# A change to a kernel

A Trainium2 kernel in Tile. Each change is traced through the code before it is run; then its result is given, and at the end why.

## The inputs

From the reference program:

~~~python
kernel_name = 'mk_sandwich_d1_jaxref_r4_d6f964'
~~~

The reference program's inputs, by name, type and shape:

~~~text
L0_attn_x: float32 [4, 1024, 256]
L0_attn_ln1_g: float32 [256]
L0_attn_ln1_b: float32 [256]
L0_attn_wq: float32 [256, 256]
L0_attn_wk: float32 [256, 256]
L0_attn_wv: float32 [256, 256]
L0_attn_wo: float32 [256, 256]
L0_attn_bo: float32 [256]
L0_attn_ln2_g: float32 [256]
L0_attn_ln2_b: float32 [256]
L0_attn_w_ff1: float32 [256, 1024]
L0_attn_b_ff1: float32 [1024]
L0_attn_w_ff2: float32 [1024, 256]
L0_attn_b_ff2: float32 [256]
L0_attn_w_d: float32 [256, 256]
L0_attn_b_d: float32 [256]
L0_ffn_norm_w: float32 [256]
L0_ffn_w1: float32 [1024, 256]
L0_ffn_w3: float32 [1024, 256]
L0_ffn_w2: float32 [256, 1024]
L0_ffn_gate_w: float32 [8, 256]
L0_ffn_a1: float32 [8, 16, 256]
L0_ffn_b1: float32 [8, 1024, 16]
L0_ffn_a3: float32 [8, 16, 256]
L0_ffn_b3: float32 [8, 1024, 16]
L0_ffn_a2: float32 [8, 16, 1024]
L0_ffn_b2: float32 [8, 256, 16]
~~~

## The kernel

This version passes the check below. Lines that stand in the diff are not repeated here, as marked.

~~~python
from contextlib import ExitStack
import concourse.bass as bass
import concourse.tile as tile
from concourse import mybir
from concourse.masks import make_identity
from concourse._compat import with_exitstack
F32 = mybir.dt.float32
U32 = mybir.dt.uint32
AF = mybir.ActivationFunctionType
ALU = mybir.AluOpType
AX = mybir.AxisListType
P = 128
D = 256
DC = D // P
HEADS, DH = 4, 64
FF = 1024
FC = FF // P
E, R = 8, 16
SCALING = 2.0
QK_SCALE = DH ** -0.25
NB, NTOK = 4, 1024
TB = 4
BLK = TB * P
BPB = NTOK // BLK
NBLK = NB * BPB
V_LN1G, V_LN1B, V_LN2G, V_LN2B, V_BFF2, V_NORM, V_BFF1 = 0, 2, 4, 6, 8, 10, 12
@with_exitstack
def sandwich_kernel(
    ctx: ExitStack,
    tc: tile.TileContext,
    x: bass.AP,
    vecs: bass.AP,
    wqv: bass.AP,
    wk: bass.AP,
    wo: bass.AP,
    bo: bass.AP,
    wff1: bass.AP,
    wff2: bass.AP,
    wd: bass.AP,
    bd: bass.AP,
    a13: bass.AP,
    gate: bass.AP,
    w1: bass.AP,
    w3: bass.AP,
    b1: bass.AP,
    b3: bass.AP,
    a2: bass.AP,
    w2: bass.AP,
    b2: bass.AP,
    out: bass.AP,
):
    nc = tc.nc
    PSUM = bass.MemoryType.PSUM
    wp = ctx.enter_context(tc.tile_pool(name="wp", bufs=1))
    sm = ctx.enter_context(tc.tile_pool(name="sm", bufs=2))
    xp = ctx.enter_context(tc.tile_pool(name="xp", bufs=4))
    bp = ctx.enter_context(tc.tile_pool(name="bp", bufs=1))
    big = ctx.enter_context(tc.tile_pool(name="big", bufs=2))
    qp = ctx.enter_context(tc.tile_pool(name="qp", bufs=2))
    mp1 = ctx.enter_context(tc.tile_pool(name="mp1", bufs=1))
    mp2 = ctx.enter_context(tc.tile_pool(name="mp2", bufs=2))
    ps = ctx.enter_context(tc.tile_pool(name="ps", bufs=2, space=PSUM))
    phh = ctx.enter_context(tc.tile_pool(name="phh", bufs=2, space=PSUM))
    pyy = ctx.enter_context(tc.tile_pool(name="pyy", bufs=1, space=PSUM))
    ident = wp.tile([P, P], F32, tag="ident", name="ident")
    make_identity(nc, ident)
    ones = wp.tile([P, P], F32, tag="ones", name="ones")
    nc.gpsimd.memset(ones, 1.0)
    neghalf = wp.tile([P, 2 * TB], F32, tag="neghalf", name="neghalf")
    nc.gpsimd.memset(neghalf, -0.5)
# ... lines 71 to 77 stand in the diff
        nc.gpsimd.memset(t, 0.0)
        cbds.append(t)
    xts = {}
    def tokens(ap, i):
        return ap[i * BLK : (i + 1) * BLK, :].rearrange("(p t) d -> p t d", t=TB)
    def load_x(i):
        xt = xp.tile([P, TB, D], F32, tag="x", name=f"x_{i}")
        nc.sync.dma_start(out=xt, in_=tokens(x, i))
        xts[i] = xt
    def load_w(eng, src, shape, name, pattern=None, **kw):
        t = wp.tile(shape, F32, tag=name, name=name)
        eng.dma_start(out=t, in_=src.rearrange(pattern, **kw) if pattern else src)
        return t
    load_x(0)
    vec = load_w(nc.scalar, vecs, [P, 20], "vec")
    wqv_s = load_w(nc.scalar, wqv, [P, DC, 2 * D], "wqv_s", "(c p) f -> p c f", p=P)
    load_x(1)
    wk_s = load_w(nc.scalar, wk, [P, DC, D], "wk_s", "(c p) f -> p c f", p=P)
    wo_s = load_w(nc.scalar, wo, [P, DC, D], "wo_s", "(c p) f -> p c f", p=P)
    bo_s = load_w(nc.scalar, bo.partition_broadcast(P), [P, D], "bo_s")
    wff2_s = mp1.tile([P, FC, D], F32, tag="actA", name="wff2_s")
    nc.sync.dma_start(out=wff2_s, in_=wff2.rearrange("(c p) f -> p c f", p=P))
    wd_s = load_w(nc.sync, wd, [P, DC, D], "wd_s", "(c p) f -> p c f", p=P)
    bd_s = load_w(nc.sync, bd.partition_broadcast(P), [P, D], "bd_s")
    wff1_s = load_w(nc.sync, wff1, [P, DC, FF], "wff1_s", "(c p) f -> p c f", p=P)
    a13_s = load_w(nc.sync, a13, [P, DC, D], "a13_s", "(c p) f -> p c f", p=P)
    gate_s = load_w(nc.sync, gate, [P, DC, E], "gate_s", "(c p) f -> p c f", p=P)
    w1_s = load_w(nc.sync, w1, [P, DC, FF], "w1_s", "(c p) f -> p c f", p=P)
    b1_s = load_w(nc.sync, b1, [P, FF], "b1_s")
    w3_s = load_w(nc.sync, w3, [P, DC, FF], "w3_s", "(c p) f -> p c f", p=P)
    b3_s = load_w(nc.sync, b3, [P, FF], "b3_s")
# ... lines 109 to 121 stand in the diff
    def flip(out_, in_):
        pe[0] += 2 * P
# ... lines 124 to 143 stand in the diff
        nc.vector.tensor_scalar(a[:, 0, :], mv[:, :, 1], eps, None, ALU.add)
        nc.vector.reciprocal(q, a[:, 0, :])
        nc.vector.tensor_tensor(q, q, mv[:, :, 1], ALU.mult)
        nc.vector.tensor_scalar(a[:, 1, :], q, eps2, None, ALU.add)
# ... lines 148 to 168 stand in the diff
    def prepare_attn():
        bv = small([P, DC], "bv", "bv", 1)
        pv = psum("pv")
        for v in range(DC):
            for c in range(DC):
# ... lines 174 to 187 stand in the diff
        for c in range(DC):
            for h in range(2):
                pt = psum(f"pwt_{c}_{h}")
# ... lines 191 to 197 stand in the diff
                for c in range(DC):
                    mm(pw[:, k * D : (k + 1) * D], wff2T[:, c, (f + k) * P : (f + k + 1) * P],
                       wd_s[:, c, :], c == 0, c == DC - 1)
# ... lines 201 to 215 stand in the diff
            for c in range(DC):
# ... lines 217 to 241 stand in the diff
            hT = blk([P, DC, BLK], "hT", f"hT_{i}")
            def to_h(c, pt):
                nc.scalar.activation(
                    hT[:, c, :], pt, AF.Identity, bias=vcol(V_LN1B, c), scale=vcol(V_LN1G, c)
                )
            yield from transposed(z_t[:, h * TB : (h + 1) * TB, :], f"h{i}", to_h)
            q_t = blk([P, TB, D], f"q{h}", f"q_{i}")
            q_ts.append(q_t)
            for jj in range(0, TB, 2):
                pq = psum(f"pq_{i}_{jj}")
                for j in (jj, jj + 1):
                    for c in range(DC):
                        mm(pq[:, (j - jj) * D : (j - jj + 1) * D], hT[:, c, j * P : (j + 1) * P],
                           wqv_s[:, c, 0:D], c == 0, c == DC - 1)
                q4 = pq.rearrange("p (h d) -> p h d", d=DH)
                qmax = small([P, 2 * HEADS], "qmax", f"qmax_{i}_{jj}")
                nc.vector.tensor_reduce(qmax, q4, AX.X, ALU.max)
                nc.vector.tensor_tensor(
# ... lines 260 to 265 stand in the diff
                for cc in range(DC):
# ... lines 267 to 302 stand in the diff
            for jj in range(0, TB, 2):
                pt = psum(f"pkt_{b}_{h}_{jj}")
                for j in (jj, jj + 1):
                    for c in range(DC):
# ... lines 307 to 324 stand in the diff
                mm(pctx[:, c * P : (c + 1) * P], wqv_s[:, cc, D + c * P : D + (c + 1) * P],
                   zk[:, cc, c * P : (c + 1) * P], cc == 0, cc == DC - 1)
        for c in range(DC):
            for o in (0, DH):
# ... lines 329 to 354 stand in the diff
                for c in range(DC):
                    mm(pa[:, (j - jj) * D : (j - jj + 1) * D], qT[:, c, j * P : (j + 1) * P],
                       mix[:, c, :], c == 0, c == DC - 1)
            nc.vector.tensor_tensor(
# ... lines 359 to 373 stand in the diff
        yield lambda: i - 1 in fed if i else once.done
        gs = [big.tile([P, FC // 2, BLK], F32, tag="big", name=f"g_{i}_{h}") for h in range(2)]
        for f in range(FC):
            pf = psum(f"pf_{i}_{f}")
            for c in range(DC):
                mm(pf, wff1_s[:, c, f * P : (f + 1) * P], h2T[:, c, :], c == 0, c == DC - 1)
# ... lines 380 to 394 stand in the diff
            for c in range(DC):
                mm(py[:, D : 2 * D], h2T[:, c, js], wd_s[:, c, :], c == 0, c == DC - 1)
            for f in range(FC):
                mm(py[:, 0:D], gs[f // 4][:, f % 4, js], wff2d_s[:, f, :], f == 0, f == FC - 1)
            nc.vector.scalar_tensor_tensor(
# ... lines 400 to 422 stand in the diff
            nc.scalar.activation(tT[:, c, :], pt, AF.Copy, scale=vcol(V_NORM, c))
        yield from transposed(t, f"t{i}", to_t)
        turned.add(i)
        pl = psum(f"pl_{i}")
        for j in range(TB):
            for c in range(DC):
                mm(pl[:, j * E : (j + 1) * E], tT[:, c, j * P : (j + 1) * P], gate_s[:, c, :],
# ... lines 430 to 458 stand in the diff
            for j in range(TB):
# ... lines 460 to 475 stand in the diff
            for c in range(DC):
                mm(pu, a13_s[:, c, a * P : (a + 1) * P], tT[:, c, :], c == 0, c == DC - 1)
# ... lines 478 to 490 stand in the diff
        def banks(n):
            return [phh.tile([P, BLK], F32, tag=f"ph{a}", name=f"ph{a}_{i}_{n}") for a in range(2)]
        def base(f):
            ph = banks(f)
            for a, (w, bw) in enumerate(wbs):
                for c in range(DC):
                    mm(ph[a], w[:, c, f * P : (f + 1) * P], tT[:, c, :], c == 0, False)
            return ph
        def inner(f, k, ph):
            for a, (w, bw) in enumerate(wbs):
                mm(ph[a], bw[:, f * P : (f + 1) * P], us[a][:, k, :], False, True,
# ... lines 502 to 526 stand in the diff
        po = banks("o")
        def share(j):
            return po[j // 2][:, j % 2 * D : (j % 2 + 1) * D]
        def up(j, f):
            mm(share(j), halves[f // 4][:, f % 4, j * P : (j + 1) * P], w2_s[:, f, :],
               j % 2 == 0 and f == 0, False, skip_group_check=True)
        def finish(jj):
            for j in (jj, jj + 1):
                mm(share(j), ym[0][:, j * P : (j + 1) * P], b2_s, False, j % 2 == 1, skip_group_check=True)
# ... lines 536 to 541 stand in the diff
            a = small([P, TB], "rsa", f"rsa_o_{i}_{jj}", 4)
            r = small([P, TB], "rs", f"rs_o_{i}_{jj}", 4)
# ... lines 544 to 599 stand in the diff
            h = next(self.steps, None)
            took = now() - began
            self.left -= took
            if h is None:
                self.done, self.left = True, 0.0
# ... lines 605 to 615 stand in the diff
            for b in range(NB)
        ]
# ... lines 618 to 659 stand in the diff
    import concourse.bacc as _bacc
    import concourse.tile as _tile
    from concourse import mybir as _mybir
    from concourse.bass_utils import run_bass_kernel_spmd as _run
    g = {n[3:]: _np.asarray(v) for n, v in inputs.items()}
    shape = g["attn_x"].shape
    laid = {
        "x": g["attn_x"].reshape(NB * NTOK, D),
        "vecs": _np.concatenate([g[n].reshape(-1, P).T for n in _VECS], axis=1),
        "wqv": _np.concatenate([g["attn_wq"], g["attn_wv"]], axis=1),
        "wk": g["attn_wk"],
        "wo": g["attn_wo"],
        "bo": g["attn_bo"],
        "wff1": g["attn_w_ff1"],
        "wff2": g["attn_w_ff2"],
        "wd": g["attn_w_d"],
        "bd": g["attn_b_d"],
        "a13": _np.concatenate([g["ffn_a1"].reshape(E * R, D), g["ffn_a3"].reshape(E * R, D)], axis=0).T,
        "gate": g["ffn_gate_w"].T,
        "w1": g["ffn_w1"].T,
        "w3": g["ffn_w3"].T,
        "b1": g["ffn_b1"].transpose(0, 2, 1).reshape(E * R, FF),
        "b3": g["ffn_b3"].transpose(0, 2, 1).reshape(E * R, FF),
        "a2": g["ffn_a2"].reshape(E * R, FF).T,
        "w2": g["ffn_w2"].T,
        "b2": g["ffn_b2"].transpose(0, 2, 1).reshape(E * R, D),
    }
    nc = _bacc.Bacc("TRN2", target_bir_lowering=False, num_devices=1)
    arrays, args = {}, []
    for name, a in laid.items():
        a = _np.ascontiguousarray(a)
        arrays[f"in_{name}_dram"] = a
        args.append(nc.dram_tensor(f"in_{name}_dram", a.shape, _mybir.dt.from_np(a.dtype), kind="ExternalInput").ap())
    args.append(nc.dram_tensor("out_0_dram", (NB * NTOK, D), F32, kind="ExternalOutput").ap())
    with _tile.TileContext(nc) as tc:
        sandwich_kernel(tc, *args)
    r = _run(nc, [arrays], core_ids=[0])
    return r.results[0]["out_0_dram"].reshape(shape)
~~~

## The check

Each version is built for the chip and then run in the instruction-level simulator with its race detector on. The run must end, and the outputs must be finite and agree with the reference within bounds. A version can fail by a data race, a semaphore race, a deadlock, NaN or inf, wrong values, a read of memory that it has not written, or a refusal by the build. The simulator fills memory that was never written with NaN and refuses most reads of bytes that still belong to an earlier tile. Tile gives a tile its slot at its first write; tiles of one tag take their slots in the order in which the code first writes them, while other ready work may be reordered; a deadlock over slots is found when the kernel is built.

## Change 1, to the kernel above

~~~diff
--- before.py
+++ after.py
@@ -71,7 +71,7 @@
     eidx = wp.tile([P, E, R], F32, tag="eidx", name="eidx")
     for e in range(E):
         nc.gpsimd.memset(eidx[:, e, :], float(e))
-    eidx_f = eidx.rearrange("p e r -> p (e r)")
+    eidx_b = eidx.rearrange("p e r -> p (e r)").unsqueeze(1).to_broadcast([P, TB, P])
     cbds = []
     for c in range(DC):
         t = wp.tile([P, P], F32, tag=f"cbd{c}", name=f"cbd{c}")
@@ -109,13 +109,33 @@
     a2_s = load_w(nc.sync, a2, [P, FC, P], "a2_s", "(c p) f -> p c f", p=P)
     w2_s = load_w(nc.sync, w2, [P, FC, D], "w2_s", "(c p) f -> p c f", p=P)
     b2_s = load_w(nc.sync, b2, [P, D], "b2_s")
+    free = {"V": 0.0, "A": 0.0, "G": 0.0}
+    pe, idle = [0.0], [0.0]
+    slots, last = [0.0, 0.0], [0]
+    def now():
+        return pe[0] / 2400.0 + idle[0]
+    def plan(engine, cost, after):
+        free[engine] = max(free[engine], now(), after) + cost
+        return free[engine] + 0.1
+    def V(cost, after=0.0):
+        return plan("V", cost, after)
+    def A(cost, after=0.0):
+        return plan("A", cost, after)
+    def G(cost, after=0.0):
+        return plan("G", cost, after)
+    def calm():
+        return free["V"] - 0.5
     def psum(name):
+        last[0] = slots.index(min(slots))
+        slots[last[0]] = 1e9
         return ps.tile([P, BLK], F32, tag="ps", name=name)
+    def read_out(end, slot=None):
+        slots[last[0] if slot is None else slot] = end
+        return end
     def blk(shape, tag, name):
         return bp.tile(shape, F32, tag=tag, name=name)
     def small(shape, tag, name, bufs=None):
         return sm.tile(shape, F32, tag=tag, name=name, **({"bufs": bufs} if bufs else {}))
-    pe = [0.0]
     def mm(out_, lhsT, rhs, start, stop, **kw):
         pe[0] += 4 * max(rhs.shape[-1], 64)
         nc.tensor.matmul(out_, lhsT=lhsT, rhs=rhs, start=start, stop=stop, **kw)
@@ -124,20 +144,22 @@
         nc.tensor.transpose(out_, in_, ident)
     def vcol(v, c):
         return vec[:, v + c : v + c + 1]
-    def stats(t, name, bufs=2):
-        st = small([P, TB, 6], "st", f"st_{name}")
-        mv = small([P, TB, 2], "mv" if bufs == 2 else "mvl", f"mv_{name}", bufs)
-        for j in range(TB):
+    def tiles(name, bufs=2):
+        return (small([P, TB, 6], "st", f"st_{name}"),
+                small([P, TB, 2], "mv" if bufs == 2 else "mvl", f"mv_{name}", bufs))
+    def stats(t, st, mv, js, after=0.0):
+        for j in js:
             nc.vector.bn_stats(out=st[:, j, :], in_=t[:, j, :])
             nc.vector.bn_aggr(out=mv[:, j, :], in_=st[:, j, :])
-        return mv
-    def rsqrt(mv, eps, name):
+            end = V(0.57, after)
+        return end
+    def rsqrt(mv, eps, name, after=0.0):
         a = small([P, TB], "rsa", f"rsa_{name}", 4)
         r = small([P, TB], "rs", f"rs_{name}", 4)
         nc.vector.tensor_scalar(a, mv[:, :, 1], eps, None, ALU.add)
         nc.gpsimd.tensor_tensor(r, a, neghalf[:, 0:TB], ALU.pow)
-        return a, r
-    def rsqrt2(mv, eps, eps2, name, tag):
+        return a, r, G(1.0, V(0.15, after))
+    def rsqrt2(mv, eps, eps2, name, tag, after=0.0):
         a = small([P, 2, TB], "r2a", f"r2a_{name}", 4)
         q = small([P, TB], "r2q", f"r2q_{name}", 4)
         r = small([P, 2, TB], tag, f"r2_{name}", 6)
@@ -148,21 +170,35 @@
         nc.gpsimd.tensor_tensor(
             r.rearrange("p a t -> p (a t)"), a.rearrange("p a t -> p (a t)"), neghalf, ALU.pow
         )
-        nc.vector.tensor_tensor(r[:, 1, :], r[:, 1, :], r[:, 0, :], ALU.mult)
-        return r
-    def normalize(dst, src, mv, r):
-        for j in range(TB):
-            nc.vector.tensor_scalar(
-                dst[:, j, :], src[:, j, :], mv[:, j, 0:1], r[:, j : j + 1],
-                ALU.subtract, ALU.mult,
-            )
+        return r, G(1.0, V(0.6, after))
+    def less_mean(mv, r, name):
+        m = small([P, TB], "lm", f"lm_{name}", 4)
+        nc.vector.scalar_tensor_tensor(m, mv[:, :, 0], -1.0, r, ALU.mult, ALU.mult)
+        return m, V(0.15)
+    def normalize(dst, src, mv, r, lm, lm_end, who):
+        ends = []
+        for j, w in enumerate(who):
+            if w == "V":
+                nc.vector.tensor_scalar(
+                    dst[:, j, :], src[:, j, :], mv[:, j, 0:1], r[:, j : j + 1],
+                    ALU.subtract, ALU.mult,
+                )
+                ends.append(V(0.41))
+            else:
+                nc.scalar.activation(
+                    dst[:, j, :], src[:, j, :], AF.Identity, bias=lm[:, j : j + 1],
+                    scale=r[:, j : j + 1],
+                )
+                ends.append(A(0.4, lm_end))
+        return max(ends)
     def transposed(src, name, evacuate):
         for c in range(DC):
             pt = psum(f"pt_{name}_{c}")
             for j in range(TB):
                 flip(pt[:, j * P : (j + 1) * P], src[:, j, c * P : (c + 1) * P])
             evacuate(c, pt)
-            yield 1.2 * c
+            end = read_out(A(0.6, now() + 0.2))
+            yield end if c == DC - 1 else 0.0
     wff2d_s = wp.tile([P, FC, D], F32, tag="wff2d", name="wff2d")
     bff1_s = wp.tile([P, FC], F32, tag="bff1", name="bff1")
     cs_s = wp.tile([P, D], F32, tag="cs", name="cs")
@@ -174,14 +210,18 @@
                 mm(pv[:, v : v + 1], wqv_s[:, c, D + v * P : D + (v + 1) * P], vcol(V_LN1B, c),
                    c == 0, c == DC - 1)
         nc.vector.tensor_copy(bv, pv[:, 0:DC])
+        yield read_out(V(0.15, now() + 0.2))
         pw = psum("pw")
         for v in range(DC):
             mm(pw[:, 0:D], bv[:, v : v + 1].to_broadcast([P, P]), wo_s[:, v, :], v == 0, v == DC - 1)
         nc.vector.tensor_tensor(bo_s, bo_s, pw[:, 0:D], ALU.add)
+        nc.vector.tensor_scalar(bo_s, bo_s, 1.0 / HEADS, None, ALU.mult)
+        read_out(V(0.8, now() + 0.2))
         for c in range(DC):
             nc.vector.tensor_scalar(
                 wqv_s[:, c, D : 2 * D], wqv_s[:, c, D : 2 * D], vcol(V_LN1G, c), None, ALU.mult
             )
+            V(0.41)
         yield 0.0
     def prepare_ff():
         wff2T = mp1.tile([P, DC, FF], F32, tag="actB", name="wff2T")
@@ -191,7 +231,8 @@
                 for j in range(4):
                     flip(pt[:, j * P : (j + 1) * P], wff2_s[:, h * 4 + j, c * P : (c + 1) * P])
                 nc.scalar.copy(wff2T[:, c, h * BLK : (h + 1) * BLK], pt)
-                yield 0.5
+                e = read_out(A(0.6, now() + 0.2))
+                yield e if c + h == 2 else 0.0
         for f in range(0, FC, 2):
             pw = psum(f"pwd_{f}")
             for k in range(2):
@@ -201,15 +242,18 @@
             nc.vector.tensor_copy(
                 wff2d_s[:, f : f + 2, :].rearrange("p f d -> p (f d)"), pw
             )
+            read_out(V(0.6, now() + 0.2))
             yield (lambda: 0 in asked) if f == 2 else 0.0
         pw = psum("pbd")
         for c in range(DC):
             mm(pw[:, 0:D], vcol(V_BFF2, c).to_broadcast([P, P]), wd_s[:, c, :], c == 0, c == DC - 1)
         nc.vector.tensor_tensor(bd_s, bd_s, pw[:, 0:D], ALU.add)
+        read_out(V(0.4, now() + 0.2))
         pw = psum("pcs")
         for c in range(DC):
             mm(pw[:, 0:D], ones, wd_s[:, c, :], c == 0, c == DC - 1)
         nc.vector.tensor_copy(cs_s, pw[:, 0:D])
+        read_out(V(0.4, now() + 0.2))
         yield 0.0
         pw = psum("pbf")
         for f in range(FC):
@@ -217,25 +261,38 @@
                 mm(pw[:, f : f + 1], wff1_s[:, c, f * P : (f + 1) * P], vcol(V_LN2B, c),
                    c == 0, c == DC - 1)
         nc.vector.tensor_tensor(bff1_s, vec[:, V_BFF1 : V_BFF1 + FC], pw[:, 0:FC], ALU.add)
+        read_out(V(0.15, now() + 0.2))
         for c in range(DC):
             nc.vector.tensor_scalar(
                 wff1_s[:, c, :], wff1_s[:, c, :], vcol(V_LN2G, c), None, ALU.mult
             )
+            V(1.2)
         yield 0.0
     qTs, norms, mixes, asked = {}, {}, {}, set()
     def front(b):
         z_t = big.tile([P, BPB * TB, D], F32, tag="big", name=f"z_{b}")
         k_t = big.tile([P, DC, NTOK], F32, tag="big", name=f"k_{b}")
         kmax = small([P, DC, BPB], "kmax", f"kmax_{b}")
+        rs = []
         for h in range(BPB):
             i = b * BPB + h
             if i not in xts:
                 load_x(i)
-            mv = stats(xts[i], f"x{i}", 5)
-            r = rsqrt2(mv, 1e-5, 1e-5, f"x{i}", "r2x")
+            st, mv = tiles(f"x{i}", 5)
+            for js in ((0, 1), (2, 3)):
+                stats(xts[i], st, mv, js)
+                yield calm()
+            rs.append((mv, *rsqrt2(mv, 1e-5, 1e-5, f"x{i}", "r2x")))
+        for h in range(BPB):
+            i = b * BPB + h
+            mv, r, end = rs[h]
+            yield end
+            rr = small([P, TB], "rr", f"rr_x{i}")
+            nc.vector.tensor_tensor(rr, r[:, 0, :], r[:, 1, :], ALU.mult)
+            lm, e = less_mean(mv, rr, f"z{i}")
             norms[i] = (mv, r)
-            normalize(z_t[:, h * TB : (h + 1) * TB, :], xts[i], mv, r[:, 1, :])
-        yield 9.0
+            zs = normalize(z_t[:, h * TB : (h + 1) * TB, :], xts[i], mv, rr, lm, e, "VVAA")
+        yield zs
         q_ts = []
         for h in range(BPB):
             i = b * BPB + h
@@ -260,6 +317,7 @@
                     q_t[:, jj : jj + 2, :].rearrange("p t (h d) -> p (t h) d", h=HEADS), q4,
                     qmax.unsqueeze(2).to_broadcast([P, 2 * HEADS, DH]), ALU.subtract,
                 )
+                qs = read_out(V(1.37, now() + 0.2))
                 yield 0.0
             for c in range(DC):
                 pk = psum(f"pk_{i}_{c}")
@@ -267,36 +325,45 @@
                     mm(pk, wk_s[:, cc, c * P : (c + 1) * P], hT[:, cc, :], cc == 0, cc == DC - 1)
                 nc.vector.tensor_reduce(kmax[:, c, h : h + 1], pk, AX.X, ALU.max)
                 nc.scalar.copy(k_t[:, c, h * BLK : (h + 1) * BLK], pk)
+                read_out(max(V(0.7, now() + 0.2), A(0.6, now() + 0.2)))
                 yield 0.0
             qf = q_t.rearrange("p t d -> p (t d)")
             nc.scalar.activation(qf, qf, AF.Exp, scale=QK_SCALE)
-            q16 = q_t.rearrange("p t (h d) -> p (t h) d", h=HEADS)
+            qe = A(1.2, qs)
+            if h == 0:
+                later = qe
+        asked.add(b)
+        kbias = small([P, DC], "kbias", f"kbias_{b}")
+        nc.vector.tensor_reduce(kbias, kmax, AX.X, ALU.max)
+        nc.vector.tensor_scalar(kbias, kbias, -QK_SCALE, None, ALU.mult)
+        kb = V(0.4)
+        ksum = small([P, DC], "ksum", f"ksum_{b}")
+        for c in range(DC):
+            nc.scalar.activation(
+                k_t[:, c, :], k_t[:, c, :], AF.Exp, bias=kbias[:, c : c + 1],
+                scale=QK_SCALE, accum_out=ksum[:, c : c + 1],
+            )
+            ke = A(1.2, kb)
+        for h in range(BPB):
+            i = b * BPB + h
+            yield max(later, calm()) if h == 0 else max(qe, calm())
+            q16 = q_ts[h].rearrange("p t (h d) -> p (t h) d", h=HEADS)
             qsum = small([P, TB * HEADS], "qsum", f"qsum_{i}")
             nc.vector.tensor_reduce(qsum, q16, AX.X, ALU.add)
             nc.vector.reciprocal(qsum, qsum)
             nc.vector.tensor_tensor(
                 q16, q16, qsum.unsqueeze(2).to_broadcast([P, TB * HEADS, DH]), ALU.mult
             )
-        asked.add(b)
-        yield 1.5
-        kbias = small([P, DC], "kbias", f"kbias_{b}")
-        nc.vector.tensor_reduce(kbias, kmax, AX.X, ALU.max)
-        nc.vector.tensor_scalar(kbias, kbias, -QK_SCALE, None, ALU.mult)
-        ksum = small([P, DC], "ksum", f"ksum_{b}")
-        for c in range(DC):
-            nc.scalar.activation(
-                k_t[:, c, :], k_t[:, c, :], AF.Exp, bias=kbias[:, c : c + 1],
-                scale=QK_SCALE, accum_out=ksum[:, c : c + 1],
-            )
-        nc.vector.reciprocal(ksum, ksum)
-        for h in range(BPB):
-            i = b * BPB + h
+            yield V(2.6)
             qT = qp.tile([P, DC, BLK], F32, tag="qT", name=f"qT_{i}")
             qTs[i] = qT
             def to_q(c, pt):
                 nc.scalar.copy(qT[:, c, :], pt)
-            for _ in transposed(q_ts[h], f"q{i}", to_q):
-                yield 3.0 if h == 0 else 0.0
+            for end in transposed(q_ts[h], f"q{i}", to_q):
+                yield 0.0
+        nc.vector.reciprocal(ksum, ksum)
+        V(0.15)
+        yield ke
         kts = []
         for h in range(BPB):
             kt = blk([P, TB, D], ("hT", "q0")[h], f"kt_{b}_{h}")
@@ -307,18 +374,22 @@
                         flip(pt[:, (j - jj) * D + c * P : (j - jj) * D + (c + 1) * P],
                              k_t[:, c, h * BLK + j * P : h * BLK + (j + 1) * P])
                 nc.scalar.copy(kt[:, jj : jj + 2, :].rearrange("p t d -> p (t d)"), pt)
-                yield 0.5
+                end = read_out(A(0.6, now() + 0.2))
+                yield 0.0
             kts.append(kt)
+        yield end
         zk = mix = mp1.tile([P, DC, D], F32, tag="mix", name=f"mix_{b}")
         for c in range(DC):
             pz = psum(f"pz_{b}_{c}")
+            slot = last[0]
             for n in range(BPB * TB):
                 mm(pz[:, 0:D], z_t[:, n, c * P : (c + 1) * P], kts[n // TB][:, n % TB, :],
                    n == 0, n == BPB * TB - 1)
                 if n % TB == TB - 1 and n < BPB * TB - 1:
                     yield 0.0
             nc.vector.tensor_copy(zk[:, c, :], pz[:, 0:D])
-            yield 1.0 * c
+            end = read_out(V(0.35, now() + 0.2), slot)
+            yield end if c else 0.0
         pctx = psum(f"pctx_{b}")
         for c in range(DC):
             for cc in range(DC):
@@ -329,26 +400,27 @@
                 nc.vector.tensor_copy(
                     cbds[c][o : o + DH, o : o + DH], pctx[o : o + DH, c * P + o : c * P + o + DH]
                 )
-        yield 1.6
+        yield read_out(V(0.9, now() + 0.2))
         pmix = psum(f"pmix_{b}")
         for c in range(DC):
             mm(pmix[:, c * D : (c + 1) * D], cbds[c], wo_s[:, c, :], True, True)
         for c in range(DC):
-            nc.vector.tensor_scalar(
-                mix[:, c, :], pmix[:, c * D : (c + 1) * D], ksum[:, c : c + 1], None, ALU.mult
-            )
+            nc.vector.scalar_tensor_tensor(
+                mix[:, c, :], pmix[:, c * D : (c + 1) * D], ksum[:, c : c + 1], bo_s,
+                ALU.mult, ALU.add,
+            )
+        end = read_out(V(0.9, now() + 0.2))
         mixes[b] = mix
-        yield 1.8
-    begun, fed, turned, ys = set(), set(), set(), {}
+        yield end
+    begun, fed, turned = set(), set(), set()
     def middle(i):
         xt, qT, mix = xts[i], qTs[i], mixes[i // BPB]
         mv, r = norms[i]
         x1 = blk([P, TB, D], "q1" if i == 1 else "x1", f"x1_{i}")
-        normalize(x1, xt, mv, r[:, 0, :])
-        nc.gpsimd.tensor_tensor(
-            x1, x1, bo_s.unsqueeze(1).to_broadcast([P, TB, D]), ALU.add
-        )
-        yield 0.0
+        lm, e = less_mean(mv, r[:, 0, :], f"x{i}")
+        x1e = normalize(x1, xt, mv, r[:, 0, :], lm, e, "AAAA")
+        yield x1e - 1.5
+        st, mv = tiles(f"x1_{i}")
         for jj in range(0, TB, 2):
             pa = psum(f"pa_{i}_{jj}")
             for j in (jj, jj + 1):
@@ -359,15 +431,20 @@
                 x1[:, jj : jj + 2, :].rearrange("p t d -> p (t d)"), pa,
                 x1[:, jj : jj + 2, :].rearrange("p t d -> p (t d)"), ALU.add,
             )
-            yield 8.0 * (jj > 0)
-        mv = stats(x1, f"x1_{i}")
-        a, r = rsqrt(mv, 1e-5, f"x1_{i}")
+            e = read_out(V(0.69, now() + 0.2))
+            e = stats(x1, st, mv, (jj, jj + 1), e)
+            yield 0.0
+        a, r, e = rsqrt(mv, 1e-5, f"x1_{i}")
+        yield e
         std = small([P, TB], "std", f"std_{i}")
         nc.vector.tensor_tensor(std, a, r, ALU.mult)
-        normalize(x1, x1, mv, r)
+        V(0.15)
+        lm, e = less_mean(mv, r, f"x1_{i}")
+        x1e = normalize(x1, x1, mv, r, lm, e, "VVAA")
         h2T = blk([P, DC, BLK], "h2T", f"h2T_{i}")
         def to_h2(c, pt):
             nc.scalar.copy(h2T[:, c, :], pt)
+        yield x1e
         yield lambda: i != 1 or 0 in fed
         yield from transposed(x1, f"h2_{i}", to_h2)
         begun.add(i)
@@ -380,15 +457,18 @@
             nc.scalar.activation(
                 gs[f // 4][:, f % 4, :], pf, AF.Gelu_apprx_tanh, bias=bff1_s[:, f : f + 1]
             )
-            yield 0.8 * (f == FC - 1)
-        yield lambda: i == 0 or i - 1 in turned
-        y = blk([P, TB, D], "y", f"y_{i}")
-        for j in range(TB):
-            nc.vector.scalar_tensor_tensor(
-                y[:, j, :], cs_s, mv[:, j, 0:1], bd_s, ALU.mult, ALU.add
-            )
-        yst = small([P, TB, 6], "st", f"st_y_{i}")
-        ymv = small([P, TB, 2], "mv", f"mv_y_{i}")
+            end = read_out(A(0.7, now() + 0.2))
+            if f == 3:
+                yield lambda: i == 0 or i - 1 in turned
+                y = blk([P, TB, D], "y", f"y_{i}")
+            if f > 3:
+                nc.vector.scalar_tensor_tensor(
+                    y[:, f - 4, :], cs_s, mv[:, f - 4, 0:1], bd_s, ALU.mult, ALU.add
+                )
+                V(0.55)
+            yield 0.0
+        yield end
+        st, mv = tiles(f"y_{i}")
         for j in range(TB):
             js = slice(j * P, (j + 1) * P)
             py = psum(f"py_{i}_{j}")
@@ -400,23 +480,34 @@
                 y[:, j, :], py[:, D : 2 * D], std[:, j : j + 1], y[:, j, :], ALU.mult, ALU.add
             )
             nc.vector.tensor_tensor(y[:, j, :], y[:, j, :], py[:, 0:D], ALU.add)
-            nc.vector.bn_stats(out=yst[:, j, :], in_=y[:, j, :])
-            nc.vector.bn_aggr(out=ymv[:, j, :], in_=yst[:, j, :])
+            read_out(V(0.9, now() + 0.2))
+            stats(y, st, mv, (j,))
             if j < TB - 1:
                 yield 0.0
         fed.add(i)
-        a, r = rsqrt(ymv, 1e-5, f"y_{i}")
-        normalize(y, y, ymv, r)
-        nc.vector.tensor_tensor(xt, xt, y, ALU.add)
-        ys[i] = y
+        a, r, e = rsqrt(mv, 1e-5, f"y_{i}")
+        yield e
+        lm, e = less_mean(mv, r, f"y_{i}")
+        e = normalize(y, y, mv, r, lm, e, "VVAA")
+        yield e - 0.4
+        st, mv = tiles(f"x3_{i}")
+        for jj in range(0, TB, 2):
+            nc.vector.tensor_tensor(
+                xt[:, jj : jj + 2, :], xt[:, jj : jj + 2, :], y[:, jj : jj + 2, :], ALU.add
+            )
+            V(0.65, e)
+            stats(xt, st, mv, (jj, jj + 1))
+            yield calm()
+        r, e = rsqrt2(mv, 1e-5, 1e-6, f"x3_{i}", "r2t")
+        yield e
+        rr = small([P, TB], "rr", f"rr_x3_{i}")
+        nc.vector.tensor_tensor(rr, r[:, 0, :], r[:, 1, :], ALU.mult)
+        V(0.15)
+        lm, e = less_mean(mv, rr, f"x3_{i}")
+        yield normalize(y, xt, mv, rr, lm, e, "VVAA")
+        yield from route(i, y)
     moe = {}
-    def route(i):
-        xt = xts[i]
-        mv = stats(xt, f"x3_{i}")
-        r = rsqrt2(mv, 1e-5, 1e-6, f"x3_{i}", "r2t")
-        t = ys[i]
-        normalize(t, xt, mv, r[:, 1, :])
-        yield 15.0
+    def route(i, t):
         yield lambda: i < 2 or i - 2 in ended
         tT = mp2.tile([P, DC, BLK], F32, tag="tT", name=f"tT_{i}")
         def to_t(c, pt):
@@ -430,29 +521,33 @@
                    c == 0, c == DC - 1)
         lg = small([P, TB, E], "lg", f"lg_{i}")
         nc.vector.tensor_copy(lg.rearrange("p t e -> p (t e)"), pl[:, 0 : TB * E])
+        read_out(V(0.15, now() + 0.2))
         top = small([P, TB, 8], "top", f"top_{i}")
         at = sm.tile([P, TB, 8], U32, tag="at", name=f"at_{i}")
         for j in range(TB):
             nc.vector.max(out=top[:, j, :], in_=lg[:, j, :])
             nc.vector.max_index(out=at[:, j, :], in_max=top[:, j, :], in_values=lg[:, j, :])
+            V(0.3)
+        den = small([P, TB], "den", f"den_{i}")
+        nc.vector.tensor_tensor(den, top[:, :, 1], top[:, :, 0], ALU.subtract)
+        nc.scalar.activation(den, den, AF.Tanh, scale=0.5)
+        d = A(0.2, V(0.15))
         atf = small([P, TB, 8], "atf", f"atf_{i}")
         nc.vector.tensor_copy(atf, at)
-        ex = small([P, TB], "ex", f"ex_{i}")
-        nc.vector.tensor_tensor(ex, top[:, :, 1], top[:, :, 0], ALU.subtract)
-        nc.scalar.activation(ex, ex, AF.Exp)
-        den = small([P, TB], "den", f"den_{i}")
-        nc.vector.tensor_scalar(den, ex, 1.0, None, ALU.add)
-        nc.vector.reciprocal(den, den)
-        nc.vector.tensor_tensor(den, den, ex, ALU.mult)
-        sels = []
+        V(0.15)
+        sels, ends = [], []
         for k in range(2):
             sel = mp1.tile([P, TB, P], F32, tag=f"sel{k}", name=f"sel_{i}_{k}")
-            for j in range(TB):
-                nc.vector.tensor_scalar(
-                    sel[:, j, :], eidx_f, atf[:, j, k : k + 1], None, ALU.is_equal
-                )
+            nc.vector.tensor_tensor(
+                sel, eidx_b, atf[:, :, k : k + 1].to_broadcast([P, TB, P]), ALU.is_equal
+            )
             sels.append(sel)
-        yield 9.0
+            ends.append(V(0.69))
+            if k == 0:
+                yield calm()
+        nc.vector.tensor_scalar(den, den, 0.5, 0.5, ALU.mult, ALU.add)
+        d = V(0.15, d)
+        yield ends[0]
         masks = []
         for k in range(2):
             pm = psum(f"pm{k}_{i}")
@@ -460,16 +555,19 @@
                 flip(pm[:, j * P : (j + 1) * P], sels[k][:, j, :])
             m = mp2.tile([P, BLK], F32, tag=f"m{k}", name=f"m{k}_{i}")
             nc.scalar.activation(m, pm, AF.Copy, scale=SCALING)
+            e = read_out(A(0.6, now() + 0.2))
             masks.append(m)
-            yield 0.0
+            yield max(ends[1], d)
+        dm = mp1.tile([P, BLK], F32, tag="sel0", name=f"dm_{i}")
+        nc.vector.tensor_tensor(dm, masks[1], masks[0], ALU.subtract)
+        V(0.69, e)
         pm = psum(f"pmw_{i}")
         for j in range(TB):
             flip(pm[:, j * P : (j + 1) * P], den[:, j : j + 1].to_broadcast([P, P]))
         wt = mp2.tile([P, BLK], F32, tag="wt", name=f"wt_{i}")
         nc.scalar.copy(wt, pm)
-        dm = mp1.tile([P, BLK], F32, tag="sel0", name=f"dm_{i}")
-        nc.gpsimd.tensor_tensor(dm, masks[1], masks[0], ALU.subtract)
-        yield 1.5
+        read_out(A(0.6, now() + 0.2))
+        yield 0.0
         us = []
         for a in range(2):
             pu = psum(f"pu_{i}_{a}")
@@ -478,13 +576,14 @@
             u = mp2.tile([P, 2, BLK], F32, tag=f"u{a}", name=f"u{a}_{i}")
             nc.vector.tensor_tensor(u[:, 0, :], pu, masks[0], ALU.mult)
             nc.vector.tensor_tensor(u[:, 1, :], pu, dm, ALU.mult)
+            e = read_out(V(1.38, now() + 0.2))
             us.append(u)
-            yield 1.6 * a
-        moe[i] = (tT, masks, wt, us)
+            yield 0.0
+        moe[i] = (tT, masks, wt, us, e)
     ended = set()
     def experts(i):
         xt = xts[i]
-        tT, masks, wt, us = moe[i]
+        tT, masks, wt, us, ready = moe[i]
         halves = [mp1.tile([P, FC // 2, BLK], F32, tag=t, name=f"{t}_{i}") for t in ("actA", "actB")]
         py = [pyy.tile([P, BLK], F32, tag=f"pya{k}", name=f"pya{k}_{i}") for k in range(2)]
         wbs = ((w1_s, b1_s), (w3_s, b3_s))
@@ -502,25 +601,28 @@
                    **({"skip_group_check": True} if k else {}))
             th = mp2.tile([P, BLK], F32, tag="th", name=f"th_{i}_{f}_{k}")
             nc.scalar.activation(th, ph[0], AF.Tanh, scale=0.5)
+            e = A(0.6, now() + 0.2)
             nc.vector.scalar_tensor_tensor(th, th, 1.0, ph[0], ALU.add, ALU.mult)
             act = mp2.tile([P, BLK], F32, tag=f"act{k}", name=f"act{k}_{i}_{f}")
             nc.vector.tensor_tensor(act, th, ph[1], ALU.mult)
-            return act
+            return act, V(1.38, e)
         def down(f, acts):
             for k in range(2):
                 mm(py[k], a2_s[:, f, :], acts[k], f == 0, f == FC - 1)
         pend, ph = None, base(0)
+        yield ready
         for f in range(FC):
-            a0 = inner(f, 0, ph)
+            a0, e = inner(f, 0, ph)
             nxt = base(f + 1) if f < FC - 1 else None
-            yield 0.0
-            a1 = inner(f, 1, ph)
+            yield e
+            a1, e = inner(f, 1, ph)
             if f:
                 down(f - 1, pend)
             ac = halves[f // 4][:, f % 4, :]
             nc.gpsimd.tensor_tensor(ac, a1, a0, ALU.subtract)
             nc.gpsimd.tensor_tensor(ac, ac, wt, ALU.mult)
             nc.gpsimd.tensor_tensor(ac, ac, a0, ALU.add)
+            G(3.8, e)
             pend, ph = (a0, a1), nxt
             yield 0.0
         o = tT.rearrange("p c n -> p (c n)").rearrange("p (t d) -> p t d", d=D)
@@ -536,6 +638,7 @@
             nc.scalar.activation(
                 o[:, jj : jj + 2, :].rearrange("p t d -> p (t d)"), po[jj // 2], AF.Copy, scale=0.5
             )
+            A(0.6, now() + 0.2)
         def end(jj, n):
             st = small([P, TB, 6], "st", f"st_o_{i}_{jj}")
             mv = small([P, TB, 2], "mv", f"mv_o_{i}_{jj}")
@@ -544,56 +647,71 @@
             for j in range(n):
                 nc.vector.bn_stats(out=st[:, j, :], in_=o[:, jj + j, :])
                 nc.vector.bn_aggr(out=mv[:, j, :], in_=st[:, j, :])
+                V(0.57, free["A"])
+                if j == 1 and n == TB:
+                    yield calm()
             nc.vector.tensor_scalar(a[:, 0:n], mv[:, 0:n, 1], 1e-5, None, ALU.add)
             nc.gpsimd.tensor_tensor(r[:, 0:n], a[:, 0:n], neghalf[:, 0:n], ALU.pow)
-            for j in range(n):
-                nc.vector.tensor_scalar(
-                    o[:, jj + j, :], o[:, jj + j, :], mv[:, j, 0:1], r[:, j : j + 1],
-                    ALU.subtract, ALU.mult,
+            yield G(1.0, V(0.15))
+            m = small([P, TB], "lm", f"lm_o_{i}_{jj}", 4)
+            nc.vector.scalar_tensor_tensor(m[:, 0:n], mv[:, 0:n, 0], -1.0, r[:, 0:n], ALU.mult, ALU.mult)
+            e = V(0.15)
+            if n == TB:
+                e = normalize(o, o, mv, r, m, e, "AAAA")
+                yield e
+                nc.gpsimd.tensor_tensor(xt, xt, o, ALU.add)
+                G(2.4)
+                nc.sync.dma_start(out=tokens(out, i), in_=xt)
+            else:
+                for j in range(n):
+                    nc.vector.tensor_scalar(
+                        o[:, jj + j, :], o[:, jj + j, :], mv[:, j, 0:1], r[:, j : j + 1],
+                        ALU.subtract, ALU.mult,
+                    )
+                nc.vector.tensor_tensor(
+                    xt[:, jj : jj + n, :], xt[:, jj : jj + n, :], o[:, jj : jj + n, :], ALU.add
                 )
-            eng = nc.gpsimd if n == TB else nc.vector
-            eng.tensor_tensor(xt[:, jj : jj + n, :], xt[:, jj : jj + n, :], o[:, jj : jj + n, :], ALU.add)
-            nc.sync.dma_start(out=tokens(out, i)[:, jj : jj + n, :], in_=xt[:, jj : jj + n, :])
+                V(1.5)
+                nc.sync.dma_start(out=tokens(out, i)[:, jj : jj + n, :], in_=xt[:, jj : jj + n, :])
+            yield 0.0
         for j in range(2):
             for f in range(FC - 1):
                 up(j, f)
-        yield 0.0
+            yield 0.0
+        yield e
         down(FC - 1, pend)
         ym = [mp2.tile([P, BLK], F32, tag="th", name=f"ym{k}_{i}") for k in range(2)]
         for k in range(2):
             nc.vector.tensor_tensor(ym[k], py[k], masks[k], ALU.mult)
+            V(0.69, now() + 0.2)
         nc.vector.tensor_tensor(ym[1], ym[1], ym[0], ALU.subtract)
         nc.vector.tensor_tensor(ym[1], ym[1], wt, ALU.mult)
         nc.vector.tensor_tensor(ym[0], ym[0], ym[1], ALU.add)
+        e = V(2.1)
         for j in range(2):
             up(j, FC - 1)
         for f in range(FC):
             up(2, f)
-        yield 0.0
+        yield e
         finish(0)
         if i == NBLK - 1:
-            end(0, 2)
+            closing.append(Stream(always, 0.0, lambda: end(0, 2)))
         for f in range(FC):
             up(3, f)
         finish(2)
-        if i == NBLK - 1:
-            end(2, 2)
-        else:
-            end(0, TB)
         ended.add(i)
+        closing.append(Stream(always, 0.0, lambda: end(2, 2) if i == NBLK - 1 else end(0, TB)))
     FRONT, MIDDLE, ROUTE, EXPERTS = 27.4, 35.1, 6.4, 83.6
-    idle = [0.0]
-    def now():
-        return pe[0] / 2400.0 + idle[0]
+    closing = []
     class Stream:
         def __init__(self, may, cost, *gs):
             self.steps = (h for g in gs for h in g())
             self.may, self.left = may, cost
             self.ready, self.done = 0.0, False
         def can(self):
-            if self.done or not self.may():
+            if self.done or not self.may() or min(slots) > now() + 0.2:
                 return False
-            self.may = lambda: True
+            self.may = always
             return self.ready <= now()
         def step(self):
             began = now()
@@ -605,11 +723,12 @@
             elif callable(h):
                 self.may = h
             else:
-                self.ready = now() + h
+                self.ready = h
             return took
     def always():
         return True
-    with tc.manual_schedule(engines={mybir.EngineType.PE}):
+    EN = mybir.EngineType
+    with tc.manual_schedule(engines={EN.PE, EN.DVE, EN.Activation, EN.Pool}):
         fronts = [
             Stream(lambda b=b: b == 0 or b * BPB - 1 in fed, FRONT,
                    *([prepare_attn] if b == 0 else []), lambda b=b: front(b))
@@ -618,42 +737,54 @@
         once = Stream(always, 0.0, prepare_ff)
         blocks = [
             Stream(lambda n=n: n // BPB in mixes and (n < 2 or n - 1 in begun), MIDDLE + ROUTE,
-                   lambda n=n: middle(n), lambda n=n: route(n))
+                   lambda n=n: middle(n))
             for n in range(NBLK)
         ]
         def sides(i):
+            yield from closing
             for n in range(max(i + 1, 0), min(i + 3, NBLK)):
                 if n % BPB == 0:
                     yield fronts[n // BPB]
                 yield blocks[n]
             if i < 0:
                 yield once
+        def side(i):
+            return next((s for s in sides(i) if s.can()), None)
+        def wait(i, main=None):
+            at = [s.ready for s in [*sides(i), *([main] if main else [])] if not s.done]
+            at.append(min(slots) - 0.2)
+            idle[0] += max(min((t for t in at if t > now()), default=now()) - now(), 0.05)
         while not blocks[0].done:
-            s = next((s for s in sides(-1) if s.can()), None)
+            s = side(-1)
             if s:
                 s.step()
             else:
-                idle[0] += 0.1
+                wait(-1)
         for i in range(NBLK):
-            main, credit, total = Stream(always, EXPERTS, lambda: experts(i)), 0.0, EXPERTS
+            main, credit = Stream(always, EXPERTS, lambda: experts(i)), 0.0
             while not main.done:
-                s = next((s for s in sides(i) if s.can()), None) if credit >= 0.0 else None
+                s = side(i) if credit >= 0.0 or main.ready > now() else None
                 if s:
                     credit -= s.step()
-                    continue
-                rest = sum(s.left for s in fronts + blocks if not s.done)
-                rate = rest / max(main.left + EXPERTS * (NBLK - 2 - i), 10.0)
-                if i + 1 < NBLK:
-                    rate = max(rate, sum(
-                        s.left for s in [fronts[(i + 1) // BPB], blocks[i + 1]] if not s.done
-                    ) / max(main.left - 20.0, 5.0))
-                credit = min(credit, 3.0) + rate * main.step()
+                elif main.ready <= now():
+                    rest = sum(s.left for s in fronts + blocks if not s.done)
+                    rate = rest / max(main.left + EXPERTS * (NBLK - 2 - i), 10.0)
+                    if i + 1 < NBLK:
+                        rate = max(rate, sum(
+                            s.left for s in [fronts[(i + 1) // BPB], blocks[i + 1]] if not s.done
+                        ) / max(main.left - 20.0, 5.0))
+                    credit = min(credit, 3.0) + rate * main.step()
+                else:
+                    wait(i, main)
             while i + 1 < NBLK and not blocks[i + 1].done:
-                s = next((s for s in sides(i) if s.can()), None)
+                s = side(i)
                 if s:
                     s.step()
                 else:
-                    idle[0] += 0.1
+                    wait(i)
+        for s in closing:
+            while not s.done:
+                s.step()
 _VECS = ["attn_ln1_g", "attn_ln1_b", "attn_ln2_g", "attn_ln2_b", "attn_b_ff2", "ffn_norm_w", "attn_b_ff1"]
 def kernel(**inputs):
     import numpy as _np
~~~

### Trace

1. Hunks in order.
- `eidx_b`: stride-0 view [128,4,128] of `eidx`.
- `free/slots/plan/read_out`: Python clock; `psum` still tag `ps`, 2 slots.
- `tiles/stats/rsqrt2`: `st`, `mv` (2 slots) are allocated apart; the in-place product `r[:,1,:]` is removed.
- `less_mean/normalize`: new tag `lm` (4 slots); some rows move to ScalarE.
- `prepare_attn`: `bo_s` scaled by 1/4. `prepare_ff`: timing only.
- `front`: new tag `rr`; q division moved after k's Exp; `bo_s` added into `mix`.
- `middle`: Pool bias add removed; `y` seeded inside the f loop; x3 stats moved in; calls `route`.
- `route`: Tanh gate, broadcast `is_equal`, `dm` on DVE.
- `experts`: `end` becomes a deferred `closing` stream; `ended.add(i)` now comes before it.
- Scheduler: DVE, ACT and Pool join PE in `manual_schedule`.

2. Is the bias fold exact? `mix[:,c,:] = pmix*ksum + bo_s`, and `bo_s` holds the same row on all partitions. `pa = qT.T @ mix` sums over 256 q entries. Each head of 64 is divided by its `qsum`, so the four heads sum to 4, and 4·(bo/4) = bo. That replaces the removed Pool add.

3. Gate. Old: e^d/(1+e^d). New: `Tanh, scale=0.5`, then ×0.5+0.5. Both equal sigmoid(d). The affine line is issued before the `pmw` flips read `den`.

4. ScalarE normalize computes r·x + lm with `lm = mean·(−1)·r`, which equals (x−mean)·r. `rr = r0·r1` replaces the old `r[:,1,:]`. `middle` reads `r[:,0,:]`, which neither version alters. In `middle`, `mv` is rebound to `mv_x1` before the `y` seed reads it. f = 4..7 writes `y[:,0..3,:]`, so all four rows exist before the `py` loop. `normalize(y, xt, …)` overwrites `y` only after both `xt += y` halves are issued. `reciprocal(ksum)` follows the `accum_out` writes and precedes the mix line. In `end(0,2)` and `end(2,2)` only columns `0:n` of `a`, `r`, `m` are written and read.

5. Operands. The mix `scalar_tensor_tensor` has one PSUM tensor input, one SBUF tensor and an SBUF pointer scalar. The Trainium skill's page "PSUM — Partial Sum Buffer" allows VectorE one PSUM tensor input. `is_equal` has two SBUF inputs starting at partition 0, shapes [128,4,128]. Identity takes [128,1] fp32 bias and scale pointers. No Pool instruction names PSUM. New SBUF is `lm` and `rr`, 32 B per partition per slot with padding, while `ex` goes.

6. Races. Tile generates every semaphore from tile accesses, and none is written by hand. The DVE reduce and ACT copy of `pk` share a bank and are serialised by Tile. Data dependencies all point forward in code order. With four engines pinned to code order, the remaining hazard is a first write that needs a slot whose last reader is written later.

7. Tag `ps`. Every `psum` is read out in the same step, except `pz`, held over `yield 0.0` at n = 3. One front runs at a time, so one slot is held. Other streams use the second slot and issue their read before the next allocation. `slot = last[0]` restores the model entry, so `min(slots)` never stays at 1e9, and `wait` advances the clock by at least 0.05.

8. Tag `tT` (2 slots). `o` aliases `tT_i` and `end` normalises it on ACT after `ended.add(i)`. If block i+2 stood at `i - 2 in ended` then, `to_t` (ACT) would need `tT_i`'s slot ahead of that normalize: a cycle. Can it be there? PE costs of `middle`: pa 3.4, flips 0.9, ff1 13.6, py 17.1, total 35, matching `MIDDLE` = 35.1. Take the furthest case, block 1 nearly fed when the prologue ends. Then rest ≈ 82+249+8 = 339 over 585, rate 0.58, about 48 per `experts`.
- experts(0): block 1 tail 8, front 1 27, block 2 about 13.
- experts(1): block 2 28, block 3 about 20.
- experts(5): blocks 6 and 7 share 167 units, so block 7 is behind.
Side steps taken while `main.ready > now()` are still charged to `credit`. Block i+2 is short of 35 at each closing, so the gate is not reached.

9. Tag `x` (4 slots). Front 2 loads x_4 and x_5 into the slots of x_0 and x_1. x_1 is freed by the DMA in closing(1). DVE stats on x_5 written before closing(1)'s `m` line would block. Front 2 needs `3 in fed` and appears from i = 2. By step 8, block 3 has about 20 of 35 at that time, so 15 units at rate 0.58 remain, over 25 µs of main. Closing(1) has four working steps of about 6 µs, costs no credit, and is first in `sides`. It finishes well before; front 3 has the same margin.

10. Tags `mv` and `st` (2 slots). Each block holds one `mv` at a time: `mv_x1` ends at f = 7, `mv_y` at its normalize, then `mv_x3`. Two blocks fit. A third holder is closing(i), until its `m` line about 4 µs in.
- Case A: block i+1 is still before `route` when experts(i) ends. The term `main.left - 20.0` pushes its PE work about 20 earlier, which covers the tail from fed to the x3 normalize, about 10 µs.
- Case B: start of experts(1). Block 2 is in ff1 with `yield 0.0` and outranks block 3. Block 3 steps only at block 2's `yield end` (18 units), then needs a second step to write `mv`. From 13 units that is about 14 µs away.
The margin in B rests on an estimate. `st` lives across a few yields; front and block i+1's tail make two holders mid-experts, when no closing is open.

11. Other tags. `y_i` is gated by `i - 1 in turned`. `dm` (tag `sel0`) is written after the flips of `sels[0]`. `kt` on `q0` follows the q transposes. `m0/m1/wt/u` of block i are last read before `ended.add(i)`. `th`, `act0/1` and `ph0/1` readers are issued before the third allocation. `lm`, `rs`, `rsa` have 4 slots for at most four streams. The final loop drains `closing`, so every output DMA is issued.

12. Weighing. The arithmetic is equivalent, each new name is written before it is read, and the operands are legal. No fault is certain. The possible one is a build-time slot deadlock on `mv`, `st` or `tT`, if the Python clock aligns streams differently from the estimate. The riskiest new access is the deferred `end` holding `mv` and `tT_i`. It is closed by `yield from closing` standing first in `sides`, together with the credit pacing. The version is expected to pass.

Verdict before the run: it passes the check (chance of passing: 66 in 100).

### Result

The version deadlocked.

~~~text
DeadlockException: Deadlock detected!
Tile mv_o_5_0_4682 (needed by I-4686, InstBNStatsAggregate from kernel.py::649) is waiting for a slot of tag 'mv' of pool 'sm' (bufs=2); all of that tag's slots are held by mv_x1_7_4580, mv_x3_6_4617.
If the tiles on a line above must be live at the same time, raise bufs= for their tag or give some of them another tag.
  line 825, in kernel: with _tile.TileContext(nc) as tc:
~~~

## Trying a fix

Step 10, Case A: `mv_x3_6` (block i+1) and `mv_x1_7` (block i+2) hold both slots when deferred closing(5) first writes `mv_o_5_0` at line 649. Their last readers come later in pinned DVE order. Tag `mv` needs a third slot, two blocks plus one closing.

~~~diff
--- before.py
+++ after.py
@@ -145,7 +145,7 @@
     def vcol(v, c):
         return vec[:, v + c : v + c + 1]
-    def tiles(name, bufs=2):
+    def tiles(name, bufs=3):
         return (small([P, TB, 6], "st", f"st_{name}"),
-                small([P, TB, 2], "mv" if bufs == 2 else "mvl", f"mv_{name}", bufs))
+                small([P, TB, 2], "mv" if bufs == 3 else "mvl", f"mv_{name}", bufs))
     def stats(t, st, mv, js, after=0.0):
         for j in js:
@@ -642,5 +642,5 @@
         def end(jj, n):
             st = small([P, TB, 6], "st", f"st_o_{i}_{jj}")
-            mv = small([P, TB, 2], "mv", f"mv_o_{i}_{jj}")
+            mv = small([P, TB, 2], "mv", f"mv_o_{i}_{jj}", 3)
             a = small([P, TB], "rsa", f"rsa_o_{i}_{jj}", 4)
             r = small([P, TB], "rs", f"rs_o_{i}_{jj}", 4)
~~~

Each block holds one `mv` at a time and at most two blocks run beside one closing, so three slots cover it; the last `end(0, 2)` and `end(2, 2)` have no blocks beside them. The third slot costs 32 B per partition, and the Python order is unchanged. `st_o_5_0` is written just before and is not reported. Remaining risks are a hidden slot deadlock behind block 7, or a race or wrong value not yet reached. Chance of passing: 80 in 100.

The patched version passed the check.

The run confirms that a third `mv` slot lets the build finish and the outputs agree; the patched version was not run on a chip. It cures the fault and keeps the whole change, at 32 B per partition. That one closing at a time stands beside two blocks rests on pacing and the priority of `closing`, not on a gate. A tag of its own for the tile in `end` is another place to mend.

## Why change 1 failed

A tile keeps its slot until its last access, read or write, and Tile writes the tiles of one tag first in code order. A first write therefore blocks for good when each holder's last read stands behind it on an engine pinned to code order.

The change pinned DVE with `EN.DVE` and moved `end` out of `experts` into `closing`. It also put `yield` between the first write of `mv_x3` and its last read.

Before it, `mv_x3` was written and last read within one step, and only PE was pinned. Tile could run later DVE readers first, so the same two slots were enough.

On a chip. The build stops while the instructions are being ordered, so no program exists and nothing reaches a chip.

The trace in hindsight. Step 10 named the right tag and the third holder, then dismissed Case A: "The term `main.left - 20.0` pushes its PE work about 20 earlier, which covers the tail". That term only feeds `credit`, which lets a side stream step when it can; nothing holds `experts(i)` back until block i+1 reaches `route`. The printed loop `while i + 1 < NBLK and not blocks[i + 1].done` exists for an unfinished block, and `closing` is first in `sides` there.

"`mv_x1` ends at f = 7" missed the `i - 1 in turned` gate at f = 3. Once block i+2 has written `mv_x1`, that slot stays taken until block i+1 is in `route`, so a closing that opens while block i+1 holds `mv_y` or `mv_x3` is a third holder.

In step 8, the 167 units can only be the two `EXPERTS` terms of the rate's denominator; as work, blocks 6 and 7 cost 83 together. Step 12 was wrong to call the closing's priority protective for `mv`: it places the blocked write first. The `st`, `tT` and `x` hazards that the trace weighed did not stop the patched version.

To carry over. When a change pins more engines to code order and adds yields between a tile's first write and its last read, count for each tag the most tiles that all steppable streams can hold at once, and compare with `bufs`. An explicit gate or a separate tag lowers that count; a pacing estimate does not.
